# A change to a kernel

A Trainium2 kernel in Tile for eight cores. Each change is traced through the code before it is run; then its result is given, and at the end why.

## The inputs

From the reference program:

~~~python
kernel_name = 'mk_adj_preln_d1_adj_128_a03a24'
_drawn_inputs = setup_float32
def setup_float32(seed: int = 0):
    np.random.seed(seed)
    _w = jnp.asarray
    def _rec_inputs():
        import jax
        import jax.numpy as jnp
        _gk = jax.random.key(0)
        x = -0.000929 + 1 * jax.random.normal(jax.random.fold_in(_gk, 1), (8192, 128), jnp.float32)
        _a = jax.random.bernoulli(jax.random.fold_in(_gk, 2), 0.000976562, (8192, 8192))
        _a = jnp.logical_or(_a, jnp.eye(8192, dtype=bool))
        _af = _a.astype(jnp.float32)
        _af = _af * jax.random.uniform(jax.random.fold_in(_gk, 3), (8192, 8192), jnp.float32, 0.05, 1e+09)
        adj = _af
        return x, adj
    x, adj = _rec_inputs()
    def _L0_gnn_setup():
        import jax, jax.numpy as jnp
        import numpy as np
        N, F_IN, F_OUT, H = (8192, 128, 128, 4)
        NEG = -1000000000.0
        key = jax.random.key(0)
        k1, k2, k3, k4, k5 = jax.random.split(key, 5)
        x = jax.random.normal(k1, (N, F_IN), dtype=jnp.float32)
        edge = jax.random.uniform(k2, (N, N)) < 0.05
        mask = jnp.where(edge, 0.0, NEG).astype(jnp.float32)
        def xavier(k, shape, fan_in, fan_out):
            lim = float(np.sqrt(6.0 / (fan_in + fan_out)))
            return jax.random.uniform(k, shape, minval=-lim, maxval=lim, dtype=jnp.float32)
        W = xavier(k3, (H, F_IN, F_OUT), F_IN, F_OUT)
        a_src = xavier(k4, (H, F_OUT), F_OUT, 1)
        a_tgt = xavier(k5, (H, F_OUT), F_OUT, 1)
        return {'x': x, 'mask': mask, 'W': W, 'a_src': a_src, 'a_tgt': a_tgt}
    _L0_gnn_all = _L0_gnn_setup()
    _L0_gnn_in = {k: v for k, v in _L0_gnn_all.items() if k in ('W', 'a_src', 'a_tgt', )}
    del _L0_gnn_all
    return {
        "x": x,
        "adj": adj,
        "L0_gnn_W": _L0_gnn_in["W"],
        "L0_gnn_a_src": _L0_gnn_in["a_src"],
        "L0_gnn_a_tgt": _L0_gnn_in["a_tgt"],
    }
def setup_float32(seed=0):
    import zlib
    import numpy as np
    out = dict(_drawn_inputs(seed))
    spreads = {}
    factors = {}
    for name, (base, spread) in spreads.items():
        noise = np.random.default_rng([zlib.crc32(name.encode()), seed]).standard_normal(out[name].shape)
        drawn = base * np.exp(spread * noise) if base else spread * noise
        out[name] = jnp.asarray(drawn.astype(out[name].dtype))
    for name, factor in factors.items():
        out[name] = (out[name] * factor).astype(out[name].dtype)
    return out
def setup_inputs():
    return {k: jnp.asarray(v).astype(jnp.bfloat16) for k, v in setup_float32(0).items()}
~~~

## The kernel

This version passes the check below.

~~~python
from contextlib import ExitStack
from concourse import mybir, masks
import concourse.bass as bass
from concourse.kernels.custom_comms.mesh import tile_mesh_allgather_device
dt = mybir.dt
AF = mybir.ActivationFunctionType
ALU = mybir.AluOpType
AX = mybir.AxisListType
GROUPS = [list(range(8))]
NC = 8
RT = 8
H = 4
BW = 112
SW = 64
def input_shard_spec():
    rows = ("core_a", "core_b", "hbm")
    return {"x": (rows, None), "adj": (rows, None)}
SIZES0 = (8,) * 8
SIZES1 = (8,) * 7 + (4, 2, 2)
LAG = 2
def is_v(ps, j, hh):
    return ((2 * j + hh) * 3) % 10 >= 3
def kernel(tc, ins, outs):
    nc = tc.nc
    f32, bf, f16 = dt.float32, dt.bfloat16, dt.float16
    x, adj = ins["x"], ins["adj"]
    Wd, asd, atd = ins["L0_gnn_W"], ins["L0_gnn_a_src"], ins["L0_gnn_a_tgt"]
    out = outs[0]
    with (
        tc.sbuf_pool(name="const", bufs=1) as cp,
        tc.sbuf_pool(name="work", bufs=2) as wp,
        tc.psum_pool(name="xps", bufs=2) as xp,
        tc.psum_pool(name="accps", bufs=1) as accp,
        ExitStack() as stack,
    ):
        prostack = ExitStack()
        pr = prostack.enter_context(tc.sbuf_pool(name="pro", bufs=1))
        xj = pr.tile([128, RT, 128], bf, name="xj")
        xo = cp.tile([128, RT, 128], bf, name="xo")
        wsb = cp.tile([128, H, 128], bf, name="wsb")
        abc = pr.tile([128, 2 * H, 128], bf, name="abc")
        nc.sync.dma_start(out=xj[:], in_=x[:, :].rearrange("(b p) f -> p b f", p=128))
        nc.scalar.dma_start(out=wsb[:], in_=Wd[:, :, :].rearrange("h f o -> f h o"))
        nc.scalar.dma_start(out=abc[:, 0:H, :], in_=asd[:, :].unsqueeze(0).to_broadcast([128, H, 128]))
        nc.scalar.dma_start(out=abc[:, H:2 * H, :], in_=atd[:, :].unsqueeze(0).to_broadcast([128, H, 128]))
        nc.sync.dma_start(out=xo[:], in_=x[:, :].rearrange("(p b) f -> p b f", p=128))
        adjt = [cp.tile([128, 10, 1024], bf, name=f"adj{k}") for k in range(2)]
        def load_adj(g):
            t = adjt[g % 2]
            c = g % NC
            cols = slice(c * 1024, c * 1024 + 1024)
            for hf in range(2):
                r0 = hf * 512
                nc.sync.dma_start(
                    out=t[0:BW, hf * 5:hf * 5 + 4, :],
                    in_=adj[r0:r0 + 448, cols].rearrange("(b p) j -> p b j", p=BW),
                )
                nc.sync.dma_start(out=t[0:SW, hf * 5 + 4, :], in_=adj[r0 + 448:r0 + 512, cols])
            return t
        idf = pr.tile([128, 128], f32, name="idf")
        idb = cp.tile([128, 128], bf, name="idb")
        idh = cp.tile([128, 128], f16, name="idh")
        ones = pr.tile([128, 128], f32, name="ones")
        masks.make_identity(nc, idf[:])
        nc.vector.tensor_copy(out=idb[:], in_=idf[:])
        nc.vector.tensor_copy(out=idh[:], in_=idf[:])
        nc.vector.memset(ones[:], 1.0)
        onesb = pr.tile([1, 1024], bf, name="onesb")
        nc.vector.memset(onesb[:], 1.0)
        for k in range(2):
            nc.scalar.dma_start(out=adjt[k][BW:BW + 1, :, :], in_=onesb[:].unsqueeze(1).to_broadcast([1, 10, 1024]))
            for q in (4, 9):
                nc.scalar.dma_start(out=adjt[k][SW:SW + 1, q, :], in_=onesb[:])
        aug = cp.tile([128, H, 2, 512], bf, name="aug")
        nc.gpsimd.memset(aug[:], 0.0)
        nc.gpsimd.tensor_copy(
            out=aug[0:BW, :, :, 0:448].rearrange("p h s (b k) -> p (h s) b k", b=4),
            in_=idb[0:BW, 0:BW].unsqueeze(1).unsqueeze(1).to_broadcast([BW, 2 * H, 4, BW]),
        )
        nc.gpsimd.tensor_copy(
            out=aug[0:SW, :, :, 448:512].rearrange("p h s k -> p (h s) k"),
            in_=idb[0:SW, 0:SW].unsqueeze(1).to_broadcast([SW, 2 * H, SW]),
        )
        hpay = cp.tile([128, 1024], bf, name="hpay")
        stpay = cp.tile([128, 64], f32, name="stpay")
        pay0 = hpay[:]
        bst = pr.tile([128, RT, 6], f32, name="bst")
        mv = pr.tile([128, RT, 2], f32, name="mv")
        rstd = pr.tile([128, RT], f32, name="rstd")
        hn = pr.tile([128, RT, 128], bf, name="hn")
        for b in range(RT):
            nc.vector.bn_stats(out=bst[:, b, :], in_=xj[:, b, :])
        for b in range(RT):
            nc.vector.bn_aggr(out=mv[:, b, :], in_=bst[:, b, :])
        nc.vector.tensor_scalar(out=rstd[:], in0=mv[:, :, 1], scalar1=1e-5, scalar2=None, op0=ALU.add)
        nc.scalar.activation(rstd[:], rstd[:], AF.Sqrt)
        nc.vector.reciprocal(out=rstd[:], in_=rstd[:])
        warm = pr.tile([128, 1], f32, name="warm")
        nc.scalar.activation(warm[:], rstd[:, 0:1], AF.Exp, scale=0.0)
        for b in range(RT):
            nc.vector.tensor_scalar(out=hn[:, b, :], in0=xj[:, b, :], scalar1=mv[:, b, 0:1], scalar2=rstd[:, b:b + 1], op0=ALU.subtract, op1=ALU.mult)
        nc.vector.tensor_scalar(out=pay0, in0=hn[:].rearrange("p b f -> p (b f)"), scalar1=0.0, scalar2=None, op0=ALU.max)
        prod = pr.tile([128, H, 128], f32, name="prod")
        wst = pr.tile([128, 2 * H], f32, name="wst")
        wstb = pr.tile([128, 2 * H], bf, name="wstb")
        for k in range(2):
            nc.vector.tensor_tensor(out=prod[:], in0=wsb[:], in1=abc[:, k * H:(k + 1) * H, :], op=ALU.mult)
            nc.vector.tensor_reduce(out=wst[:, k * H:(k + 1) * H], in_=prod[:], op=ALU.add, axis=AX.X)
        nc.vector.tensor_copy(out=wstb[:], in_=wst[:])
        wrep = cp.tile([128, H, 128], bf, name="wrep")
        nc.vector.tensor_copy(out=wrep[:], in_=wst[:, 0:H].unsqueeze(2).to_broadcast([128, H, 128]))
        hT = cp.tile([128, 1024], bf, name="hT")
        hTp = xp.tile([128, 1024], bf, name="X")
        for b in range(RT):
            nc.tensor.transpose(hTp[:, b * 128:b * 128 + 128], pay0[:, b * 128:b * 128 + 128], idb[:])
        nc.vector.tensor_copy(out=hT[:], in_=hTp[:])
        stp = xp.tile([128, RT, 2 * H], f32, name="X")
        for b in range(RT):
            nc.tensor.matmul(stp[:, b, :], hT[:, b * 128:b * 128 + 128], wstb[:], start=(b == 0), stop=True, skip_group_check=True)
        nc.vector.tensor_copy(out=stpay[:], in_=stp[:].rearrange("p b k -> p (b k)"))
        all0 = cp.tile([128, NC, 1024], bf, name="all0")
        allst = cp.tile([128, NC, 64], f32, name="allst")
        tile_mesh_allgather_device(tc, allst[:], stpay[:], "R p f -> S p R f", replica_groups=GROUPS, stream="st")
        tile_mesh_allgather_device(tc, all0[:], hpay[:], "R p f -> S p R f", replica_groups=GROUPS, stream="h")
        s08 = cp.tile([128, H, 1024], f16, name="s08")
        smx = cp.tile([128, H], f32, name="smx")
        srow = cp.tile([1, 2, 2, 512], bf, name="srow")
        def score_rows(ps):
            for h in (2 * ps, 2 * ps + 1):
                sp = xp.tile([128, 1024], f32, name="X")
                for hf in range(2):
                    nc.tensor.matmul(sp[:, hf * 512:hf * 512 + 512], wrep[:, h, :], hT[:, hf * 512:hf * 512 + 512])
                nc.scalar.activation(s08[:, h, :], sp[:], AF.Copy, scale=0.8)
                nc.vector.tensor_scalar(out=srow[0:1, h % 2, :, :].rearrange("p s k -> p (s k)"), in0=sp[0:1, :], scalar1=0.2, scalar2=None, op0=ALU.mult)
                nc.vector.tensor_reduce(out=smx[:, h:h + 1], in_=sp[:], op=ALU.max, axis=AX.X)
            hs = slice(2 * ps, 2 * ps + 2)
            nc.scalar.dma_start(out=aug[BW:BW + 1, hs, :, 0:448], in_=srow[:, :, :, 0:448])
            nc.scalar.dma_start(out=aug[SW:SW + 1, hs, :, 448:512], in_=srow[:, :, :, 448:512])
        score_rows(0)
        NJ = NC * RT
        nthr = cp.tile([128, NJ, H], f32, name="nthr")
        base = cp.tile([128, NJ, H], f32, name="base")
        def thresholds(c0, c1, ps):
            n = (c1 - c0) * RT
            js = slice(c0 * RT, c1 * RT)
            hs = slice(2 * ps, 2 * ps + 2)
            tcol = allst[:, c0:c1, :].rearrange("p r (b k) -> p (r b) k", k=2 * H)[:, :, H + 2 * ps:H + 2 * ps + 2]
            zt = wp.tile([128, NJ, 2], f32, name="zt", bufs=1)
            nc.vector.tensor_scalar(out=nthr[:, js, hs], in0=tcol, scalar1=-0.8, scalar2=None, op0=ALU.mult)
            nc.vector.tensor_tensor(out=zt[:, 0:n, :], in0=tcol, in1=smx[:, hs].unsqueeze(1).to_broadcast([128, n, 2]), op=ALU.add)
            nc.vector.scalar_tensor_tensor(out=zt[:, 0:n, :], in0=zt[:, 0:n, :], scalar=0.2, in1=zt[:, 0:n, :], op0=ALU.mult, op1=ALU.max)
            nc.vector.tensor_tensor(out=base[:, js, hs], in0=tcol, in1=zt[:, 0:n, :], op=ALU.subtract)
        thresholds(0, 1, 0)
        prostack.close()
        wtp = stack.enter_context(tc.sbuf_pool(name="wts", bufs=17, reuse_waits="tile"))
        amax = cp.tile([128, NJ], f32, name="amax")
        racc = cp.tile([128, 1024], f32, name="racc")
        def col_max(g, t):
            c = g % NC
            t1 = wp.tile([128, 4, 1024], bf, name="t1", bufs=1)
            nc.vector.tensor_tensor(out=t1[0:BW], in0=t[0:BW, 0:4, :], in1=t[0:BW, 5:9, :], op=ALU.max)
            nc.vector.tensor_tensor(out=t1[0:BW, 0:2, :], in0=t1[0:BW, 0:2, :], in1=t1[0:BW, 2:4, :], op=ALU.max)
            nc.vector.tensor_tensor(out=t1[0:BW, 0, :], in0=t1[0:BW, 0, :], in1=t1[0:BW, 1, :], op=ALU.max)
            for k in (4, 9):
                nc.vector.tensor_tensor(out=t1[0:SW, 0, :], in0=t1[0:SW, 0, :], in1=t[0:SW, k, :], op=ALU.max)
            tp = xp.tile([128, RT, BW], bf, name="X")
            for b in range(RT):
                nc.tensor.transpose(tp[:, b, :], t1[0:BW, 0, b * 128:b * 128 + 128], idb[0:BW, 0:BW])
            js = slice(c * RT, c * RT + RT)
            nc.vector.tensor_reduce(out=amax[:, js], in_=tp[:], op=ALU.max, axis=AX.X)
        def open_group(ps, j0, n):
            js, hs = slice(j0, j0 + n), slice(2 * ps, 2 * ps + 2)
            bias = wp.tile([128, RT, 2], f32, name="bias")
            pay = wp.tile([128, 2, n, 2], f32, name="pay")
            nc.vector.tensor_tensor(out=bias[:, 0:n, :], in0=base[:, js, hs], in1=amax[:, js].unsqueeze(2).to_broadcast([128, n, 2]), op=ALU.subtract)
            nc.vector.tensor_scalar(out=pay[:, 0, 0:n, :], in0=bias[:, 0:n, :], scalar1=-1.0, scalar2=None, op0=ALU.mult)
            return bias, pay
        def tiles(ps, j, t, q, bias, pay):
            jt = j % RT
            w = wtp.tile([128, 2, 1024], bf, name="w")
            for hh in range(2):
                h = 2 * ps + hh
                X = xp.tile([128, 1024], f32, name="X")
                v = is_v(ps, j, hh)
                if not v:
                    y = wp.tile([128, 1024], f16, name="y", bufs=3)
                    nc.gpsimd.tensor_scalar(out=y[:], in0=s08[:, h, :], scalar1=60000.0, scalar2=nthr[:, j, h:h + 1], op0=ALU.min, op1=ALU.max)
                    for hf in range(2):
                        nc.tensor.matmul(X[:, hf * 512:hf * 512 + 512], idh[:], y[:, hf * 512:hf * 512 + 512], start=True, stop=True, skip_group_check=True)
                for hf in range(2):
                    for b in range(5):
                        k, n = (BW + 1, BW) if b < 4 else (SW + 1, SW)
                        o = hf * 512 + b * BW
                        nc.tensor.matmul(
                            X[:, o:o + n], t[0:k, hf * 5 + b, jt * 128:jt * 128 + 128], aug[0:k, h, hf, b * BW:b * BW + n],
                            start=(v and b == 0), stop=True, skip_group_check=True,
                        )
                src = X
                if v:
                    src = wp.tile([128, 1024], f32, name="xv", bufs=2)
                    nc.vector.scalar_tensor_tensor(out=src[:], in0=s08[:, h, :], scalar=nthr[:, j, h:h + 1], in1=X[:], op0=ALU.max, op1=ALU.add)
                nc.scalar.activation(w[:, hh, :], src[:], AF.Exp, bias=bias[:, q, hh:hh + 1], accum_out=pay[:, 1, q, hh:hh + 1])
            return w
        def send(n, pay):
            ev = wp.tile([128, NC, 2, n * 2], f32, name="ev")
            tile_mesh_allgather_device(
                tc, ev[:].rearrange("p r k q -> p r (k q)"), pay[:].rearrange("p k a b -> p (k a b)"),
                "R p f -> S p R f", replica_groups=GROUPS, stream="l",
            )
            return ev
        def receive(j0, n, pay, ev):
            Q = 2 * n
            mx = wp.tile([128, 2 * RT], f32, name="mx")
            d = wp.tile([128, NC + 1, 2 * RT], f32, name="d")
            el = wp.tile([128, NC, 2 * RT], f32, name="el")
            lg = wp.tile([128, 2 * RT], f32, name="lg")
            cc = wp.tile([128, 2 * RT], f32, name="cc")
            hc = wp.tile([128, RT, 2, 128], bf, name="hc")
            nc.vector.tensor_reduce(out=mx[:, 0:Q], in_=ev[:, :, 0, 0:Q].rearrange("p r q -> p q r"), op=ALU.max, axis=AX.X)
            nc.vector.tensor_tensor(out=d[:, 0:NC, 0:Q], in0=ev[:, :, 0, 0:Q], in1=mx[:, 0:Q].unsqueeze(1).to_broadcast([128, NC, Q]), op=ALU.subtract)
            nc.vector.tensor_tensor(out=d[:, NC, 0:Q], in0=pay[:, 0, :, :].rearrange("p a b -> p (a b)")[:, 0:Q], in1=mx[:, 0:Q], op=ALU.subtract)
            nc.scalar.activation(d[:, :, 0:Q], d[:, :, 0:Q], AF.Exp)
            nc.vector.tensor_tensor(out=el[:, :, 0:Q], in0=d[:, 0:NC, 0:Q], in1=ev[:, :, 1, 0:Q], op=ALU.mult)
            nc.vector.tensor_reduce(out=lg[:, 0:Q], in_=el[:, :, 0:Q].rearrange("p r q -> p q r"), op=ALU.add, axis=AX.X)
            nc.vector.reciprocal(out=lg[:, 0:Q], in_=lg[:, 0:Q])
            nc.vector.tensor_tensor(out=cc[:, 0:Q], in0=lg[:, 0:Q], in1=d[:, NC, 0:Q], op=ALU.mult)
            for q in range(n):
                c, jt = divmod(j0 + q, RT)
                for hh in range(2):
                    nc.gpsimd.tensor_scalar(
                        out=hc[:, q, hh, :], in0=all0[:, c, jt * 128:jt * 128 + 128],
                        scalar1=cc[:, 2 * q + hh:2 * q + hh + 1], scalar2=1.0, op0=ALU.mult, op1=ALU.mult,
                    )
            return hc
        acc = {}
        def main(ps, j, hcq, w):
            if ps not in acc:
                acc[ps] = accp.tile([128, 2, 1024], f32, name="acc")
            for hh in range(2):
                for hf in range(2):
                    nc.tensor.matmul(
                        acc[ps][:, hh, hf * 512:hf * 512 + 512], hcq[:, hh, :], w[:, hh, hf * 512:hf * 512 + 512],
                        start=(j == 0), stop=(j == NJ - 1),
                    )
        def finish(ps):
            for hh in range(2):
                h = 2 * ps + hh
                z = wp.tile([128, 1024], bf, name="z", bufs=1)
                nc.vector.tensor_copy(out=z[:], in_=acc[ps][:, hh, :])
                v = xp.tile([128, RT, 128], f32, name="X")
                for b in range(RT):
                    zb = z[:].rearrange("f (p b) -> f b p", b=RT)
                    hb = hT[:].rearrange("f (p b) -> f b p", b=RT)
                    nc.tensor.matmul(v[:, b, :], zb[:, b, :], wsb[:, h, :], start=(b % 4 == 0), stop=True, skip_group_check=True)
                    nc.tensor.matmul(v[:, b, :], hb[:, b, :], idb[:], start=False, stop=True, skip_group_check=True)
                vf = v[:].rearrange("p b o -> p (b o)")
                mn = wp.tile([128, 1024], f32, name="mn", bufs=1)
                nc.vector.tensor_scalar(out=mn[:], in0=vf, scalar1=0.0, scalar2=None, op0=ALU.min)
                nc.scalar.activation(mn[:], mn[:], AF.Exp)
                if h == 0:
                    nc.vector.scalar_tensor_tensor(out=racc[:], in0=vf, scalar=0.0, in1=mn[:], op0=ALU.max, op1=ALU.add)
                else:
                    nc.vector.scalar_tensor_tensor(out=mn[:], in0=vf, scalar=0.0, in1=mn[:], op0=ALU.max, op1=ALU.add)
                    nc.vector.tensor_tensor(out=racc[:], in0=racc[:], in1=mn[:], op=ALU.add)
        groups = []
        for ps in range(2):
            j0 = 0
            for n in (SIZES0 if ps == 0 else SIZES1):
                groups.append((ps, j0, n))
                j0 += n
        at = {0: load_adj(0), 1: load_adj(1)}
        col_max(0, at[0])
        todo = []
        pend = None
        first = True
        for gi, (ps, j0, n) in enumerate(groups):
            bias, pay = open_group(ps, j0, n)
            ws = []
            for q in range(n):
                j = j0 + q
                g = ps * NC + j // RT
                if pend is not None and q == min(LAG, n - 1):
                    pp, pj, pn, ppay, pev, pws = pend
                    hc = receive(pj, pn, ppay, pev)
                    todo += [(pp, pj + k, hc[:, k], pws[k]) for k in range(pn)]
                    pend = None
                rest = n - q
                for _ in range(-(-len(todo) // rest) if q >= min(LAG, n - 1) else 0):
                    main(*todo.pop(0))
                ws.append(tiles(ps, j, at[g], q, bias, pay))
                if j % RT == RT - 1 and g + 2 < 2 * NC:
                    at[g + 2] = load_adj(g + 2)
                if j % RT == 3 and ps == 0 and g + 1 < NC:
                    if first:
                        thresholds(1, NC, 0)
                        score_rows(1)
                        thresholds(0, NC, 1)
                        first = False
                    col_max(g + 1, at[g + 1])
            if ps == 1 and j0 == 0:
                finish(0)
            pend = (ps, j0, n, pay, send(n, pay), ws)
        pp, pj, pn, ppay, pev, pws = pend
        hc = receive(pj, pn, ppay, pev)
        for k in range(pn):
            main(pp, pj + k, hc[:, k], pws[k])
        finish(1)
        stack.close()
        fp = stack.enter_context(tc.sbuf_pool(name="finp", bufs=1, reuse_waits="tile"))
        res = cp.tile([128, 1024], bf, name="res")
        nc.vector.tensor_scalar(out=racc[:], in0=racc[:], scalar1=0.25, scalar2=-1.0, op0=ALU.mult, op1=ALU.add)
        nc.vector.tensor_tensor(out=res[:], in0=racc[:], in1=xo[:].rearrange("p b f -> p (b f)"), op=ALU.add)
        fin = fp.tile([128, NC, 1024], bf, name="fin")
        tile_mesh_allgather_device(tc, fin[:], res[:], "R p f -> S p R f", replica_groups=GROUPS)
        nc.sync.dma_start(out=out[:, :].rearrange("(r p b) f -> p r (b f)", r=NC, p=128), in_=fin[:])
~~~

## The check

Each version is built for the chip and then run in the instruction-level simulator with its race detector on. The run must end, and the outputs must be finite and agree with the reference within bounds. A version can fail by a data race, a semaphore race, a deadlock, NaN or inf, wrong values, a read of memory that it has not written, or a refusal by the build. The simulator fills memory that was never written with NaN and refuses most reads of bytes that still belong to an earlier tile. Tile gives a tile its slot at its first write; tiles of one tag take their slots in the order in which the code first writes them, while other ready work may be reordered; a deadlock over slots is found when the kernel is built.

## Change 1, to the kernel above

~~~diff
--- before.py
+++ after.py
@@ -15,11 +15,11 @@
 def input_shard_spec():
     rows = ("core_a", "core_b", "hbm")
     return {"x": (rows, None), "adj": (rows, None)}
-SIZES0 = (8,) * 8
-SIZES1 = (8,) * 7 + (4, 2, 2)
-LAG = 2
-def is_v(ps, j, hh):
-    return ((2 * j + hh) * 3) % 10 >= 3
+SIZES = ((8,) * 8, (16,) * 4, (16,) * 4, (16, 16, 16, 8, 4, 2, 2))
+LAG = 6
+NMAX = 16
+def is_v(h, j):
+    return (j * 3) % 10 >= 3
 def kernel(tc, ins, outs):
     nc = tc.nc
     f32, bf, f16 = dt.float32, dt.bfloat16, dt.float16
@@ -29,7 +29,7 @@
     with (
         tc.sbuf_pool(name="const", bufs=1) as cp,
         tc.sbuf_pool(name="work", bufs=2) as wp,
-        tc.psum_pool(name="xps", bufs=2) as xp,
+        tc.psum_pool(name="xps", bufs=3) as xp,
         tc.psum_pool(name="accps", bufs=1) as accp,
         ExitStack() as stack,
     ):
@@ -124,35 +124,35 @@
         tile_mesh_allgather_device(tc, all0[:], hpay[:], "R p f -> S p R f", replica_groups=GROUPS, stream="h")
         s08 = cp.tile([128, H, 1024], f16, name="s08")
         smx = cp.tile([128, H], f32, name="smx")
-        srow = cp.tile([1, 2, 2, 512], bf, name="srow")
-        def score_rows(ps):
-            for h in (2 * ps, 2 * ps + 1):
-                sp = xp.tile([128, 1024], f32, name="X")
-                for hf in range(2):
-                    nc.tensor.matmul(sp[:, hf * 512:hf * 512 + 512], wrep[:, h, :], hT[:, hf * 512:hf * 512 + 512])
-                nc.scalar.activation(s08[:, h, :], sp[:], AF.Copy, scale=0.8)
-                nc.vector.tensor_scalar(out=srow[0:1, h % 2, :, :].rearrange("p s k -> p (s k)"), in0=sp[0:1, :], scalar1=0.2, scalar2=None, op0=ALU.mult)
-                nc.vector.tensor_reduce(out=smx[:, h:h + 1], in_=sp[:], op=ALU.max, axis=AX.X)
-            hs = slice(2 * ps, 2 * ps + 2)
-            nc.scalar.dma_start(out=aug[BW:BW + 1, hs, :, 0:448], in_=srow[:, :, :, 0:448])
-            nc.scalar.dma_start(out=aug[SW:SW + 1, hs, :, 448:512], in_=srow[:, :, :, 448:512])
-        score_rows(0)
+        def score_row(h):
+            sp = xp.tile([128, 1024], f32, name="X")
+            for hf in range(2):
+                nc.tensor.matmul(sp[:, hf * 512:hf * 512 + 512], wrep[:, h, :], hT[:, hf * 512:hf * 512 + 512])
+            srow = wp.tile([1, 2, 512], bf, name="srow")
+            nc.vector.tensor_scalar(out=srow[0:1, :, :].rearrange("p s k -> p (s k)"), in0=sp[0:1, :], scalar1=0.2, scalar2=None, op0=ALU.mult)
+            nc.scalar.activation(s08[:, h, :], sp[:], AF.Copy, scale=0.8)
+            nc.vector.tensor_reduce(out=smx[:, h:h + 1], in_=sp[:], op=ALU.max, axis=AX.X)
+            nc.sync.dma_start(out=aug[BW:BW + 1, h, :, 0:448], in_=srow[:, :, 0:448])
+            nc.sync.dma_start(out=aug[SW:SW + 1, h, :, 448:512], in_=srow[:, :, 448:512])
+        score_row(0)
         NJ = NC * RT
-        nthr = cp.tile([128, NJ, H], f32, name="nthr")
-        base = cp.tile([128, NJ, H], f32, name="base")
-        def thresholds(c0, c1, ps):
+        nthr = cp.tile([128, H, NJ], f32, name="nthr")
+        base = cp.tile([128, H, NJ], f32, name="base")
+        def thresholds(c0, c1, h):
             n = (c1 - c0) * RT
             js = slice(c0 * RT, c1 * RT)
-            hs = slice(2 * ps, 2 * ps + 2)
-            tcol = allst[:, c0:c1, :].rearrange("p r (b k) -> p (r b) k", k=2 * H)[:, :, H + 2 * ps:H + 2 * ps + 2]
-            zt = wp.tile([128, NJ, 2], f32, name="zt", bufs=1)
-            nc.vector.tensor_scalar(out=nthr[:, js, hs], in0=tcol, scalar1=-0.8, scalar2=None, op0=ALU.mult)
-            nc.vector.tensor_tensor(out=zt[:, 0:n, :], in0=tcol, in1=smx[:, hs].unsqueeze(1).to_broadcast([128, n, 2]), op=ALU.add)
-            nc.vector.scalar_tensor_tensor(out=zt[:, 0:n, :], in0=zt[:, 0:n, :], scalar=0.2, in1=zt[:, 0:n, :], op0=ALU.mult, op1=ALU.max)
-            nc.vector.tensor_tensor(out=base[:, js, hs], in0=tcol, in1=zt[:, 0:n, :], op=ALU.subtract)
+            tcol = allst[:, c0:c1, :].rearrange("p r (b k) -> p r b k", k=2 * H)[:, :, :, H + h]
+            zt = wp.tile([128, NC, RT], f32, name="zt", bufs=1)
+            z = zt[:, c0:c1, :]
+            nv = nthr[:, h, js].rearrange("p (r b) -> p r b", b=RT)
+            bv = base[:, h, js].rearrange("p (r b) -> p r b", b=RT)
+            nc.vector.tensor_scalar(out=nv, in0=tcol, scalar1=-0.8, scalar2=None, op0=ALU.mult)
+            nc.vector.tensor_scalar(out=z, in0=tcol, scalar1=smx[:, h:h + 1], scalar2=None, op0=ALU.add)
+            nc.vector.scalar_tensor_tensor(out=z, in0=z, scalar=0.2, in1=z, op0=ALU.mult, op1=ALU.max)
+            nc.vector.tensor_tensor(out=bv, in0=tcol, in1=z, op=ALU.subtract)
         thresholds(0, 1, 0)
         prostack.close()
-        wtp = stack.enter_context(tc.sbuf_pool(name="wts", bufs=17, reuse_waits="tile"))
+        wtp = stack.enter_context(tc.sbuf_pool(name="wts", bufs=34, reuse_waits="tile"))
         amax = cp.tile([128, NJ], f32, name="amax")
         racc = cp.tile([128, 1024], f32, name="racc")
         def col_max(g, t):
@@ -168,143 +168,147 @@
                 nc.tensor.transpose(tp[:, b, :], t1[0:BW, 0, b * 128:b * 128 + 128], idb[0:BW, 0:BW])
             js = slice(c * RT, c * RT + RT)
             nc.vector.tensor_reduce(out=amax[:, js], in_=tp[:], op=ALU.max, axis=AX.X)
-        def open_group(ps, j0, n):
-            js, hs = slice(j0, j0 + n), slice(2 * ps, 2 * ps + 2)
-            bias = wp.tile([128, RT, 2], f32, name="bias")
-            pay = wp.tile([128, 2, n, 2], f32, name="pay")
-            nc.vector.tensor_tensor(out=bias[:, 0:n, :], in0=base[:, js, hs], in1=amax[:, js].unsqueeze(2).to_broadcast([128, n, 2]), op=ALU.subtract)
-            nc.vector.tensor_scalar(out=pay[:, 0, 0:n, :], in0=bias[:, 0:n, :], scalar1=-1.0, scalar2=None, op0=ALU.mult)
+        def open_group(h, j0, n):
+            js = slice(j0, j0 + n)
+            bias = wp.tile([128, NMAX], f32, name="bias")
+            pay = wp.tile([128, 2, n], f32, name="pay")
+            nc.vector.tensor_tensor(out=bias[:, 0:n], in0=base[:, h, js], in1=amax[:, js], op=ALU.subtract)
+            nc.vector.tensor_tensor(out=pay[:, 0, :], in0=amax[:, js], in1=base[:, h, js], op=ALU.subtract)
             return bias, pay
-        def tiles(ps, j, t, q, bias, pay):
+        def tile_y(h, j):
+            y = wp.tile([128, 1024], f16, name="y", bufs=3)
+            nc.vector.tensor_scalar(out=y[:], in0=s08[:, h, :], scalar1=nthr[:, h, j:j + 1], scalar2=None, op0=ALU.max)
+            return y
+        def tile_w(h, j, t, q, bias, pay, y):
             jt = j % RT
-            w = wtp.tile([128, 2, 1024], bf, name="w")
-            for hh in range(2):
-                h = 2 * ps + hh
-                X = xp.tile([128, 1024], f32, name="X")
-                v = is_v(ps, j, hh)
-                if not v:
-                    y = wp.tile([128, 1024], f16, name="y", bufs=3)
-                    nc.gpsimd.tensor_scalar(out=y[:], in0=s08[:, h, :], scalar1=60000.0, scalar2=nthr[:, j, h:h + 1], op0=ALU.min, op1=ALU.max)
-                    for hf in range(2):
-                        nc.tensor.matmul(X[:, hf * 512:hf * 512 + 512], idh[:], y[:, hf * 512:hf * 512 + 512], start=True, stop=True, skip_group_check=True)
+            w = wtp.tile([128, 1024], bf, name="w")
+            X = xp.tile([128, 1024], f32, name="X")
+            if y is not None:
                 for hf in range(2):
-                    for b in range(5):
-                        k, n = (BW + 1, BW) if b < 4 else (SW + 1, SW)
-                        o = hf * 512 + b * BW
-                        nc.tensor.matmul(
-                            X[:, o:o + n], t[0:k, hf * 5 + b, jt * 128:jt * 128 + 128], aug[0:k, h, hf, b * BW:b * BW + n],
-                            start=(v and b == 0), stop=True, skip_group_check=True,
-                        )
-                src = X
-                if v:
-                    src = wp.tile([128, 1024], f32, name="xv", bufs=2)
-                    nc.vector.scalar_tensor_tensor(out=src[:], in0=s08[:, h, :], scalar=nthr[:, j, h:h + 1], in1=X[:], op0=ALU.max, op1=ALU.add)
-                nc.scalar.activation(w[:, hh, :], src[:], AF.Exp, bias=bias[:, q, hh:hh + 1], accum_out=pay[:, 1, q, hh:hh + 1])
+                    nc.tensor.matmul(X[:, hf * 512:hf * 512 + 512], idh[:], y[:, hf * 512:hf * 512 + 512], start=True, stop=True, skip_group_check=True)
+            for hf in range(2):
+                for b in range(5):
+                    k, n = (BW + 1, BW) if b < 4 else (SW + 1, SW)
+                    o = hf * 512 + b * BW
+                    nc.tensor.matmul(
+                        X[:, o:o + n], t[0:k, hf * 5 + b, jt * 128:jt * 128 + 128], aug[0:k, h, hf, b * BW:b * BW + n],
+                        start=(y is None and b == 0), stop=True, skip_group_check=True,
+                    )
+            src = X
+            if y is None:
+                src = wp.tile([128, 1024], f32, name="xv", bufs=2)
+                nc.vector.scalar_tensor_tensor(out=src[:], in0=s08[:, h, :], scalar=nthr[:, h, j:j + 1], in1=X[:], op0=ALU.max, op1=ALU.add)
+            nc.scalar.activation(w[:], src[:], AF.Exp, bias=bias[:, q:q + 1], accum_out=pay[:, 1, q:q + 1])
             return w
         def send(n, pay):
-            ev = wp.tile([128, NC, 2, n * 2], f32, name="ev")
+            ev = wp.tile([128, NC, 2, n], f32, name="ev")
             tile_mesh_allgather_device(
-                tc, ev[:].rearrange("p r k q -> p r (k q)"), pay[:].rearrange("p k a b -> p (k a b)"),
+                tc, ev[:].rearrange("p r k q -> p r (k q)"), pay[:].rearrange("p k a -> p (k a)"),
                 "R p f -> S p R f", replica_groups=GROUPS, stream="l",
             )
             return ev
         def receive(j0, n, pay, ev):
-            Q = 2 * n
-            mx = wp.tile([128, 2 * RT], f32, name="mx")
-            d = wp.tile([128, NC + 1, 2 * RT], f32, name="d")
-            el = wp.tile([128, NC, 2 * RT], f32, name="el")
-            lg = wp.tile([128, 2 * RT], f32, name="lg")
-            cc = wp.tile([128, 2 * RT], f32, name="cc")
-            hc = wp.tile([128, RT, 2, 128], bf, name="hc")
-            nc.vector.tensor_reduce(out=mx[:, 0:Q], in_=ev[:, :, 0, 0:Q].rearrange("p r q -> p q r"), op=ALU.max, axis=AX.X)
-            nc.vector.tensor_tensor(out=d[:, 0:NC, 0:Q], in0=ev[:, :, 0, 0:Q], in1=mx[:, 0:Q].unsqueeze(1).to_broadcast([128, NC, Q]), op=ALU.subtract)
-            nc.vector.tensor_tensor(out=d[:, NC, 0:Q], in0=pay[:, 0, :, :].rearrange("p a b -> p (a b)")[:, 0:Q], in1=mx[:, 0:Q], op=ALU.subtract)
-            nc.scalar.activation(d[:, :, 0:Q], d[:, :, 0:Q], AF.Exp)
-            nc.vector.tensor_tensor(out=el[:, :, 0:Q], in0=d[:, 0:NC, 0:Q], in1=ev[:, :, 1, 0:Q], op=ALU.mult)
-            nc.vector.tensor_reduce(out=lg[:, 0:Q], in_=el[:, :, 0:Q].rearrange("p r q -> p q r"), op=ALU.add, axis=AX.X)
-            nc.vector.reciprocal(out=lg[:, 0:Q], in_=lg[:, 0:Q])
-            nc.vector.tensor_tensor(out=cc[:, 0:Q], in0=lg[:, 0:Q], in1=d[:, NC, 0:Q], op=ALU.mult)
+            mx = wp.tile([128, NMAX], f32, name="mx")
+            d = wp.tile([128, NC + 1, NMAX], f32, name="d")
+            el = wp.tile([128, NC, NMAX], f32, name="el")
+            lg = wp.tile([128, NMAX], f32, name="lg")
+            cc = wp.tile([128, NMAX], f32, name="cc")
+            hc = wp.tile([128, NMAX, 128], bf, name="hc")
+            nc.vector.tensor_reduce(out=mx[:, 0:n], in_=ev[:, :, 0, :].rearrange("p r q -> p q r"), op=ALU.max, axis=AX.X)
+            nc.vector.tensor_tensor(out=d[:, 0:NC, 0:n], in0=ev[:, :, 0, :], in1=mx[:, 0:n].unsqueeze(1).to_broadcast([128, NC, n]), op=ALU.subtract)
+            nc.vector.tensor_tensor(out=d[:, NC, 0:n], in0=pay[:, 0, :], in1=mx[:, 0:n], op=ALU.subtract)
+            nc.scalar.activation(d[:, :, 0:n], d[:, :, 0:n], AF.Exp)
+            nc.vector.tensor_tensor(out=el[:, :, 0:n], in0=d[:, 0:NC, 0:n], in1=ev[:, :, 1, :], op=ALU.mult)
+            nc.vector.tensor_reduce(out=lg[:, 0:n], in_=el[:, :, 0:n].rearrange("p r q -> p q r"), op=ALU.add, axis=AX.X)
+            nc.vector.reciprocal(out=lg[:, 0:n], in_=lg[:, 0:n])
+            nc.vector.tensor_tensor(out=cc[:, 0:n], in0=lg[:, 0:n], in1=d[:, NC, 0:n], op=ALU.mult)
             for q in range(n):
                 c, jt = divmod(j0 + q, RT)
-                for hh in range(2):
-                    nc.gpsimd.tensor_scalar(
-                        out=hc[:, q, hh, :], in0=all0[:, c, jt * 128:jt * 128 + 128],
-                        scalar1=cc[:, 2 * q + hh:2 * q + hh + 1], scalar2=1.0, op0=ALU.mult, op1=ALU.mult,
-                    )
+                eng = nc.gpsimd if n > 4 else nc.vector
+                eng.tensor_scalar(
+                    out=hc[:, q, :], in0=all0[:, c, jt * 128:jt * 128 + 128],
+                    scalar1=cc[:, q:q + 1], scalar2=1.0, op0=ALU.mult, op1=ALU.mult,
+                )
             return hc
         acc = {}
-        def main(ps, j, hcq, w):
-            if ps not in acc:
-                acc[ps] = accp.tile([128, 2, 1024], f32, name="acc")
-            for hh in range(2):
-                for hf in range(2):
-                    nc.tensor.matmul(
-                        acc[ps][:, hh, hf * 512:hf * 512 + 512], hcq[:, hh, :], w[:, hh, hf * 512:hf * 512 + 512],
-                        start=(j == 0), stop=(j == NJ - 1),
-                    )
-        def finish(ps):
-            for hh in range(2):
-                h = 2 * ps + hh
-                z = wp.tile([128, 1024], bf, name="z", bufs=1)
-                nc.vector.tensor_copy(out=z[:], in_=acc[ps][:, hh, :])
-                v = xp.tile([128, RT, 128], f32, name="X")
-                for b in range(RT):
-                    zb = z[:].rearrange("f (p b) -> f b p", b=RT)
-                    hb = hT[:].rearrange("f (p b) -> f b p", b=RT)
-                    nc.tensor.matmul(v[:, b, :], zb[:, b, :], wsb[:, h, :], start=(b % 4 == 0), stop=True, skip_group_check=True)
-                    nc.tensor.matmul(v[:, b, :], hb[:, b, :], idb[:], start=False, stop=True, skip_group_check=True)
-                vf = v[:].rearrange("p b o -> p (b o)")
-                mn = wp.tile([128, 1024], f32, name="mn", bufs=1)
-                nc.vector.tensor_scalar(out=mn[:], in0=vf, scalar1=0.0, scalar2=None, op0=ALU.min)
-                nc.scalar.activation(mn[:], mn[:], AF.Exp)
-                if h == 0:
-                    nc.vector.scalar_tensor_tensor(out=racc[:], in0=vf, scalar=0.0, in1=mn[:], op0=ALU.max, op1=ALU.add)
-                else:
-                    nc.vector.scalar_tensor_tensor(out=mn[:], in0=vf, scalar=0.0, in1=mn[:], op0=ALU.max, op1=ALU.add)
-                    nc.vector.tensor_tensor(out=racc[:], in0=racc[:], in1=mn[:], op=ALU.add)
+        def main(h, j, hcq, w):
+            if h not in acc:
+                acc[h] = accp.tile([128, 1024], f32, name="acc")
+            for hf in range(2):
+                nc.tensor.matmul(
+                    acc[h][:, hf * 512:hf * 512 + 512], hcq, w[:, hf * 512:hf * 512 + 512],
+                    start=(j == 0), stop=(j == NJ - 1),
+                )
+        def finish(h):
+            z = wp.tile([128, 1024], bf, name="z", bufs=1)
+            nc.vector.tensor_copy(out=z[:], in_=acc[h][:])
+            v = xp.tile([128, RT, 128], f32, name="X")
+            for b in range(RT):
+                zb = z[:].rearrange("f (p b) -> f b p", b=RT)
+                hb = hT[:].rearrange("f (p b) -> f b p", b=RT)
+                nc.tensor.matmul(v[:, b, :], zb[:, b, :], wsb[:, h, :], start=(b % 4 == 0), stop=True, skip_group_check=True)
+                nc.tensor.matmul(v[:, b, :], hb[:, b, :], idb[:], start=False, stop=True, skip_group_check=True)
+            vf = v[:].rearrange("p b o -> p (b o)")
+            mn = wp.tile([128, 1024], f32, name="mn", bufs=1)
+            nc.vector.tensor_scalar(out=mn[:], in0=vf, scalar1=0.0, scalar2=None, op0=ALU.min)
+            nc.scalar.activation(mn[:], mn[:], AF.Exp)
+            if h == 0:
+                nc.vector.scalar_tensor_tensor(out=racc[:], in0=vf, scalar=0.0, in1=mn[:], op0=ALU.max, op1=ALU.add)
+            else:
+                nc.vector.scalar_tensor_tensor(out=mn[:], in0=vf, scalar=0.0, in1=mn[:], op0=ALU.max, op1=ALU.add)
+                nc.vector.tensor_tensor(out=racc[:], in0=racc[:], in1=mn[:], op=ALU.add)
         groups = []
-        for ps in range(2):
+        for h in range(H):
             j0 = 0
-            for n in (SIZES0 if ps == 0 else SIZES1):
-                groups.append((ps, j0, n))
+            for n in SIZES[h]:
+                groups.append((h, j0, n))
                 j0 += n
+        order = [(h, j) for h in range(H) for j in range(NJ)]
         at = {0: load_adj(0), 1: load_adj(1)}
         col_max(0, at[0])
         todo = []
         pend = None
-        first = True
-        for gi, (ps, j0, n) in enumerate(groups):
-            bias, pay = open_group(ps, j0, n)
+        ys = {}
+        def want_y(k):
+            if k < len(order) and not is_v(*order[k]):
+                ys[k] = tile_y(*order[k])
+        for k in range(2):
+            want_y(k)
+        k = 0
+        for gi, (h, j0, n) in enumerate(groups):
+            bias, pay = open_group(h, j0, n)
             ws = []
             for q in range(n):
                 j = j0 + q
-                g = ps * NC + j // RT
-                if pend is not None and q == min(LAG, n - 1):
-                    pp, pj, pn, ppay, pev, pws = pend
+                g = h * NC + j // RT
+                lag = min(LAG, n - 1)
+                if pend is not None and q == lag:
+                    ph, pj, pn, ppay, pev, pws = pend
                     hc = receive(pj, pn, ppay, pev)
-                    todo += [(pp, pj + k, hc[:, k], pws[k]) for k in range(pn)]
+                    todo += [(ph, pj + i, hc[:, i, :], pws[i]) for i in range(pn)]
                     pend = None
-                rest = n - q
-                for _ in range(-(-len(todo) // rest) if q >= min(LAG, n - 1) else 0):
+                want_y(k + 2)
+                ws.append(tile_w(h, j, at[g], q, bias, pay, ys.pop(k, None)))
+                for _ in range(-(-len(todo) // (n - q)) if q >= lag else 0):
                     main(*todo.pop(0))
-                ws.append(tiles(ps, j, at[g], q, bias, pay))
-                if j % RT == RT - 1 and g + 2 < 2 * NC:
+                if j % RT == RT - 1 and g + 2 < H * NC:
                     at[g + 2] = load_adj(g + 2)
-                if j % RT == 3 and ps == 0 and g + 1 < NC:
-                    if first:
+                if j % RT == 3 and h == 0 and g + 1 < NC:
+                    if g == 0:
                         thresholds(1, NC, 0)
-                        score_rows(1)
-                        thresholds(0, NC, 1)
-                        first = False
                     col_max(g + 1, at[g + 1])
-            if ps == 1 and j0 == 0:
-                finish(0)
-            pend = (ps, j0, n, pay, send(n, pay), ws)
-        pp, pj, pn, ppay, pev, pws = pend
+                if h + 1 < H and j == 40:
+                    score_row(h + 1)
+                    thresholds(0, NC, h + 1)
+                k += 1
+            if h > 0 and j0 == 0:
+                finish(h - 1)
+            pend = (h, j0, n, pay, send(n, pay), ws)
+        ph, pj, pn, ppay, pev, pws = pend
         hc = receive(pj, pn, ppay, pev)
-        for k in range(pn):
-            main(pp, pj + k, hc[:, k], pws[k])
-        finish(1)
+        for i in range(pn):
+            main(ph, pj + i, hc[:, i, :], pws[i])
+        finish(H - 1)
         stack.close()
         fp = stack.enter_context(tc.sbuf_pool(name="finp", bufs=1, reuse_waits="tile"))
         res = cp.tile([128, 1024], bf, name="res")
~~~

### Trace

**Step 1. The diff, hunk by hunk.**
- Constants: `SIZES` per head, `LAG = 6`, `NMAX = 16`, `is_v(h, j)`.
- `xps` goes from 2 to 3 slots of tag `X`.
- `score_row(h)` replaces `score_rows(ps)`. `srow` moves from `cp` to `wp`, and its DMAs move to `nc.sync`.
- `nthr` and `base` become `[128, H, NJ]`; `thresholds` handles one head.
- `wts` goes from 17 slots of `[128,2,1024]` to 34 of `[128,1024]`.
- `open_group`, `tile_y`, `tile_w`, `send`, `receive`, `main` and `finish` handle one head. `y` moves to Vector and is written two tiles early.
- The loop runs four heads, g = 0..31, with `main` after `tile_w`.

**Step 2. PSUM space.** `X` at `[128,1024]` f32 is 4096 bytes, two banks. Three slots are 6 banks; `acc` at `[128,1024]` f32 is 2. The sum is 8, exactly the 16 KiB per partition. The old sum was 4 + 4 banks. It fits, and each 512-column half sits in its own bank.

**Step 3. SBUF space.** The kernel is nearly full, so the change is counted per partition.
- `wts`: 17·4096 = 69632 and 34·2048 = 69632.
- `srow`: 4096 in `cp` becomes 2·2048 in `wp`.
- `zt`: 512 becomes 256.
- `ev`: 8·2·16·4 = 1024, as with the old n=8.
- `hc`: 16·128·2 = 4096, as before. `pay` 128, `d` 576, `el` 512 and `bias` 64 all match.
- `nthr` and `base`: 1024 each, unchanged.

The absolute sum is about: const 93200, work 2·8640 + 28928 = 46208, wts 69632, in all 209040 bytes. The limit is about 212992 by the Trainium skill's SBUF page (≈208 KiB usable). The change is −256 bytes, so there is no new pressure.

**Step 4. Are `nthr`, `base` and `amax` written before each read?** `thresholds(0, 1, 0)` fills j 0..7 of head 0. `want_y(0)` and `want_y(1)` precede the loop; only j=0 is a non-v tile. At j=3, `want_y(5)` finds 15%10=5, so no y is made. `thresholds(1, NC, 0)` then runs at j=3, g=0. `want_y(8)` comes at j=6, after it.

For head 1, `score_row(1)` and `thresholds(0, NC, 1)` run at j=40 of head 0; `want_y` reaches head 1's j=0 at j=62. `open_group(0, 8, 8)` needs `amax` 8..15, written by `col_max(1, …)` at j=3. A 16-wide group of head 1 needs all of `amax`; the last `col_max(7)` is at j=51 of head 0. Every read has a writer.

**Step 5. Shapes in `thresholds`.** `tcol` is `[128, c1-c0, 8]`; column b·8 + H + h is the target score stored by `stp`. `nv` and `bv` split `js` as `(r b)` with b=8, also `[128, c1-c0, 8]`. `z = zt[:, c0:c1, :]` agrees. `smx[:, h:h+1]` is a legal f32 pointer scalar. The values equal the old formula.

**Step 6. Is the source row in `aug` ready?** `srow[:, :, 0:448]` is `[1,2,448]`, and `aug[BW:BW+1, h, :, 0:448]` is the same; the tail is `[1,2,64]` on row 64. The memset and identity copies of `aug` precede in the code. The DMAs sit on the sync queue with `load_adj`; at j=39 `load_adj` waits for that tile's matmuls, which read head h's row, never h+1's. No cycle arises, and Tile orders DMA before matmul.

**Step 7. `y` without the clamp at 60000.** `tile_y` takes max of f16 `s08` and `nthr`. The old min came before the max and bound only above 60000. Scores are sums over 128 features of normalised values with xavier weights, far below that. Dropping the min changes no value.

y tiles fall at j = 0, 4, 7, 10, 14…; at most one or two are alive, with 3 slots. `ys.pop(k, None)` is keyed by k, which rises once per tile. Is k clobbered? The inner uses are function locals, and the comprehension uses `i`, so k equals h·64 + j. When no y exists, `is_v` holds, and `start=(y is None and b == 0)` is set on the first matmul of each half, clearing each bank once.

**Step 8. `w` slots.** For groups A, B, C of 16: at B's q=6 seven B tiles exist, then ⌈16/10⌉ = 2 `main` calls run. At q=15, `n - q` is 1 and the rest of `todo` drains. C's tile 2 is the 35th and reuses A0, whose `main` ran during B. Live tiles never exceed 32 plus one being written. Last groups: sizes 8, 4, 2, 2 give lags 6, 3, 1, 1. With n=2, q=1 all 4 entries drain. The final receive handles 2. Sizes sum to 64 per head: 8·8, 4·16, and 48+8+4+2+2.

**Step 9. Does the single `acc` slot deadlock?** Head h+1's group 0 receives head h's last group at q=6 and drains it by q=15; then `finish(h)` reads `acc[h]`. The first `main(h+1, 0)` comes in group 1, after `finish(h)` in the code. The slot frees in time. `finish(H - 1)` covers head 3, and `racc` is initialised at h=0.

**Step 10. `receive` and `send`.** The payload is `[max n | sum n]`; `ev[:, :, 0, :]` and `ev[:, :, 1, :]` split it alike. `d[:, NC]` uses `pay[:, 0, :]` = amax − base, the negative of `bias`. All nine rows of `d` are written before the Exp. `hc` on Vector for n ≤ 4 has SBUF operands and an f32 pointer. `pay`, `ev` and `hc` have two slots, and group i is consumed in group i+1. The all-gather's body is not printed; its order is the same on every core.

**Step 11. `adj` reuse.** `load_adj(g + 2)` follows the last `tile_w` of g and stops at 31. Rows 112 and 64 keep their ones, because loads write 0..111 and 0..63.

**Step 12. Weighing.** No fault was found. The riskiest new access is the early read of `nthr` in `tile_y`, closed by `thresholds(1, NC, 0)` at j=3 and by `j == 40`. The single `acc` slot is closed by `finish(h - 1)` after the drain. What remains is the unseen all-gather with small payloads (16 bytes at n=2). The forecast is a pass.

Verdict before the run: it passes the check (chance of passing: 83 in 100).

### Result

The version passed the check.

## Why change 1 passed

A near version read memory that it had not written, or went out of bounds:

~~~text
concourse.bass_interp.WorkerFailure: Worker process crashed during simulation: 1 (exit code 1), 2 (exit code 1), 3 (exit code 1), 4 (exit code 1), 5 (exit code 1), 6 (exit code 1), 8 (exit code 1)
Worker 1 raised RuntimeError: Attempt to read data for sbuf tensor base_238 (id: 36) accessed memory that's partially uninitialized
(The other workers' errors are in this exception's `raised`, and on stderr.)
~~~

From that version to this one:

~~~diff
--- before.py
+++ after.py
@@ -16,5 +16,5 @@
     rows = ("core_a", "core_b", "hbm")
     return {"x": (rows, None), "adj": (rows, None)}
-SIZES = ((16,) * 4, (16,) * 4, (16,) * 4, (16, 16, 16, 8, 4, 2, 2))
+SIZES = ((8,) * 8, (16,) * 4, (16,) * 4, (16, 16, 16, 8, 4, 2, 2))
 LAG = 6
 NMAX = 16
~~~

It holds because the first group of head 0 is no wider than what has been filled when it opens. Before the loop only `thresholds(0, 1, 0)` and `col_max(0, at[0])` have run. They write j 0..7 of `base[:, 0, :]` and of `amax`. `open_group(0, 0, n)` then reads `base[:, h, js]` and `amax[:, js]` with `js = slice(j0, j0 + n)`. With `SIZES[0] = (8,) * 8` that is exactly 0..7.

The second group reads 8..15, after `thresholds(1, NC, 0)` and `col_max(1, …)` at j=3. Each later chunk's `col_max` comes at j%8 = 3 of the chunk before it. Heads 1 to 3 may open at 16, because `thresholds(0, NC, h + 1)` runs at `j == 40` and the last `col_max` at j=51 of head 0.

The near version differs only in `(16,) * 4` for head 0. Its first `open_group` reads 0..15 while 8..15 come only later in the code. Tile orders accesses that the code makes; it cannot supply a write the code places after the read. The message says so: "sbuf tensor base_238", "partially uninitialized". `amax` has the same hole in that version, though the message names only `base`. The rule that unwritten memory may as a rule not be read is the check's own.

The trace in hindsight. The forecast was right. Step 4 decided it: it records that `thresholds(0, 1, 0)` "fills j 0..7 of head 0" and puts `col_max(1, …)` at j=3, before `open_group(0, 8, 8)`. It does not spell out the first call, `open_group(0, 0, 8)`, against those eight columns, and Step 12 names the `nthr` read in `tile_y` as riskiest. The near version shows that the tighter place is the `base` read, set by head 0's group width.

One sentence of Step 4 is false as written: a 16-wide group of head 1 does not need "all of `amax`" but reads 16 of its columns, and only the head's four groups together read all 64. The conclusion stands, because every column of `amax` is written by j=51 of head 0. The space total of 209040 bytes recounts correctly.

Step 10 rested on the unprinted all-gather body; the passing run settles that doubt, the 16-byte payload at n=2 included, for the simulator only. A chip run is not run.

To carry over. When a change widens or regroups a loop's batches, compare the first batch's slice with the columns its producers have written before it opens, for every operand of the opening instruction, because a producer placed inside the loop comes too late for that batch.
